# A change to a kernel

A Trainium2 kernel in raw Bass for eight cores. Each change is traced through the code before it is run; then its result is given, and at the end why.

## The inputs

From the reference program:

~~~python
kernel_name = 'mk_macaron_d2_jaxref_1024_b7f178'
~~~

The reference program's inputs, by name, type and shape, before any split over the cores:

~~~text
L0_attn_x: float32 [8, 2048, 1024]
L0_attn_W_qkv: float32 [3072, 1024]
L0_attn_W_o: float32 [1024, 1024]
L0_attn_b_o: float32 [1024]
L0_ffn_w1: float32 [4096, 1024]
L0_ffn_conv_w: float32 [4096, 1, 3]
L0_ffn_conv_b: float32 [4096]
L0_ffn_w2: float32 [1024, 4096]
L1_attn_Wq: float32 [512, 1024]
L1_attn_Wk: float32 [512, 1024]
L1_attn_Wv: float32 [512, 1024]
L1_attn_Wo: float32 [1024, 512]
L1_ffn_gate_W: float32 [8, 1024]
L1_ffn_expert_W: float32 [8, 1024, 1024]
L1_ffn_out_W: float32 [1024, 1024]
~~~

## The kernel

This version passes the check below. Parts that the changes do not touch are left out, as marked.

~~~python
import numpy as np
import ml_dtypes
from contextlib import ExitStack
import concourse.bass as bass
import concourse.mybir as mybir
from concourse.bass_utils import run_bass_kernel_spmd
F32 = mybir.dt.float32
BF16 = mybir.dt.bfloat16
I8 = mybir.dt.int8
I32 = mybir.dt.int32
F8 = mybir.dt.float8e4
AF = mybir.ActivationFunctionType
ALU = mybir.AluOpType
AX = mybir.AxisListType
T = 2048
T_ = T
D = 1024
DC = D // 128
HF = 4096
HC = HF // 128
NQ = 4
QT = T // NQ
NT = T // 128
KV = 512
KVC = KV // 128
# ... lines 26 to 34 left out
class EM:
# ... lines 36 to 41 left out
        self.own = {}
# ... lines 43 to 45 left out
    def emit(self, eng, fn, wait=(), inc=None, inc_n=1):
        wait = [t for t in wait if t is not None]
# ... lines 48 to 65 left out
    def go(self, eng, fn, wait=(), mark=True, dma=None):
# ... lines 67 to 81 left out
        elif mark:
            sem, n = self.own[eng], 1
# ... lines 84 to 95 left out
    def wait_only(self, eng, wait):
        w = [(s.h, int(v)) for (s, v) in (t for t in wait if t is not None) if v > 0]
        def run(engine, w=w):
            for h, v in w:
                engine.wait_ge(h, v)
        self.q[eng].append(run)
# ... lines 102 to 113 left out
def build_program():
# ... lines 115 to 167 left out
    with ctx:
        em = EM(nc, ctx)
# ... lines 170 to 180 left out
        Spe = em.sem("Spe")
        Sdv = em.sem("Sdv")
        Ssc = em.sem("Ssc")
        Sgp = em.sem("Sgp")
        Sst = em.sem("Sst")
        em.self_sems = {"vector": Sdv, "scalar": Ssc, "gpsimd": Sgp}
        em.own = {"vector": Sdv, "scalar": Ssc, "gpsimd": Sgp, "tensor": Spe}
# ... lines 188 to 211 left out
        def dma(ch, dst, src, wait=()):
# ... lines 213 to 217 left out
        def mm(out_ap, lhsT_ap, rhs_ap, start, stop, wait=(), inc=None,
               tile_position=None):
# ... lines 220 to 224 left out
        def tt(eng, out_ap, a_ap, b_ap, op, wait=(), inc=None):
            em.emit(eng, lambda e, o=out_ap, a=a_ap, b=b_ap, p=op:
                    e.tensor_tensor(o, a, b, p), wait=wait, inc=inc)
        def tsc(eng, out_ap, in_ap, s1, s2, op0, op1=None, wait=(), inc=None):
# ... lines 229 to 235 left out
        def stt(eng, out_ap, in0_ap, scal, in1_ap, op0, op1, wait=(),
                inc=None):
# ... lines 238 to 240 left out
        def cp(eng, out_ap, in_ap, wait=(), inc=None):
# ... lines 242 to 247 left out
        def red(eng, out_ap, in_ap, op, absval=False, wait=(), inc=None):
# ... lines 249 to 252 left out
        def recip(eng, out_ap, in_ap, wait=(), inc=None):
# ... lines 254 to 261 left out
        def transpose(out_ap, in_ap, ident, wait=(), inc=None):
# ... lines 263 to 265 left out
        def memset(eng, ap, val, wait=(), inc=None):
            em.emit(eng, lambda e, a=ap, v=val: e.memset(a, v),
                    wait=wait, inc=inc)
        ALL_CHAINS = [CHX, CST, CR, CDN] + CW + CQ + CG
        def guard():
            return [(Sdv, Sdv.c), (Ssc, Ssc.c), (Sgp, Sgp.c), (Spe, Spe.c)] + \
# ... lines 272 to 286 left out
        def barrier():
            for e in EM.ENGS:
                em.wait_only(e, guard())
# ... lines 290 to 299 left out
        def attn_l0(x_src, x_dst):
            barrier()
            with ExitStack() as actx:
                asb = lambda n, s, d: actx.enter_context(
                    nc.sbuf_tensor(uid(n), s, d))
                sps = [actx.enter_context(nc.psum_tensor(
                    uid("asps"), [128, 1024], F32)) for _ in range(2)]
                pps = actx.enter_context(nc.psum_tensor(
                    uid("apps"), [128, 512], F32))
                ups = [actx.enter_context(nc.psum_tensor(
                    uid("aups"), [128, 512], F32)) for _ in range(2)]
                jps = actx.enter_context(nc.psum_tensor(
                    uid("ajps"), [128, 512], F32))
                xln = asb("axln", [128, DC * T], BF16)
                vt = asb("avt", [128, NT * NH * 65], BF16)
                ao = asb("aao", [128, DC * T], BF16)
                qkb = asb("aqkb", [128, 2 * T], BF16)
                hd = asb("ahd", [128, 12 * T], BF16)
# ... lines 318 to 321 left out
                et = [asb("aet", [128, 1024], BF16) for _ in range(3)]
                big2 = sh_b
                wqk = [asb("awqk", [128, DC * 256], BF16) for _ in range(2)]
                lnb = sh_a
                mx = [asb("amx", [128, 128], F32) for _ in range(2)]
# ... lines 327 to 332 stand in the diff
                wo = hd[:, 8 * T:12 * T]
                stg = [big2[0:65, i * T:(i + 1) * T] for i in range(2)]
                rbc = [big2[:, (2 + i) * T:(3 + i) * T] for i in range(2)]
# ... lines 336 to 342 left out
                res = [lnb[:, i * 512:(i + 1) * 512] for i in range(8)] + \
                    [xln[:, i * 1024:(i + 1) * 1024].bitcast(F32)
# ... lines 345 to 350 left out
                kp = qkb[:, T:2 * T]
                def dsem(n):
                    s = em.sem(uid(n))
                    DMA_SEMS.append(s)
                    return s
                s_xq = [[dsem("axq") for _ in range(2)] for _ in range(2)]
                s_wv = dsem("awv")
                s_wqk = [dsem("awqk") for _ in range(2)]
                s_65 = [dsem("a65") for _ in range(3)]
                s_nm = [dsem("anm") for _ in range(2)]
                s_ao = [dsem("aao") for _ in range(2)]
                s_dn = [dsem("adn") for _ in range(2)]
                s_wo = dsem("awo")
                s_res = [dsem("ares") for _ in range(32)]
                def dget(sem, dst, src, wait=(), eng="sync"):
                    return em.go(eng, lambda e: e.dma_start(dst, src),
                                 wait=wait, dma=sem)
                def P(fn, wait=(), mark=True):
                    return em.go("tensor", fn, wait=wait, mark=mark)
                def V(fn, wait=()):
                    return em.go("vector", fn, wait=wait)
# ... lines 372 to 379 left out
                def after(n, fn):
                    later.append([n, fn])
                def tick():
                    for it in later:
                        it[0] -= 1
                    while later and later[0][0] <= 0:
                        later.pop(0)[1]()
                def load_wqk(t):
                    b = t % 2
                    for i in range(2):
                        tk["wqk", t] = dget(
# ... lines 391 to 395 left out
                            wait=[tk.get(("proj", t - 2))], eng="gpsimd")
                load_wqk(0)
                for dc in range(DC):
                    tk["wv"] = dget(s_wv, wv[:, dc * D:(dc + 1) * D],
# ... lines 400 to 403 left out
                    bass.AP(vt, 64, [[NT * NH * 65, 128], [65, NT * NH]]),
                    1.0))
                for b in range(3):
# ... lines 407 to 412 stand in the diff
                        tk["x", q, h] = dget(
                            s_xq[i][h],
                            v3(xq[i][:, h * 2048:(h + 1) * 2048], 4),
                            x_src[h * 512:(h + 1) * 512,
                                  q * QT:(q + 1) * QT]
                            .rearrange("(a p) t -> p a t", p=128),
                            wait=[tk.get(("xln", q - 2))])
                def ln_stats(q):
                    for r in range(4):
# ... lines 422 to 428 left out
                        for j in range(2):
                            f, l = (r == 0 and j == 0), (r == 3 and j == 1)
                            P(lambda e, i=i, j=j, f=f, l=l: e.matmul(
                                ups[0][:, :], ones_k[:, :],
                                xb[i][:, j * 512:(j + 1) * 512],
                                start=f, stop=l),
                              wait=[t1, t2, tk.get("u0f"), tk.get("u1f")],
                              mark=False)
                            t3 = P(lambda e, i=i, j=j, f=f, l=l: e.matmul(
                                ups[1][:, :], ones_k[:, :],
# ... lines 439 to 441 left out
                    tk["m"] = A(lambda e: e.copy(m_sb, ups[0][:, :]),
                                wait=[t3, tk.get("mf"), tk.get("mf2")])
                    t = A(lambda e: e.activation(v_sb, ups[0][:, :],
                                                 AF.Square),
                          wait=[tk.get("vf")])
                    tk["u0f"] = t
                    t = V(lambda e: e.scalar_tensor_tensor(
                        v_sb, ups[1][:, :], 1e-5, v_sb, ALU.add,
                        ALU.subtract), wait=[t])
                    tk["u1f"] = t
                    t = A(lambda e: e.activation(v_sb, v_sb, AF.Sqrt),
                          wait=[t])
                    tk["r"] = V(lambda e: e.reciprocal(r_sb, v_sb),
                                wait=[t])
                    tk["vf"] = tk["r"]
                def ln_apply(q):
# ... lines 458 to 469 left out
                    for h, c in ((0, c0), (1, c1)):
                        t = V(lambda e, h=h: e.tensor_tensor(
                            bass.AP(xln, h * 4 * T + q * QT,
                                    [[DC * T, 128], [T, 4], [1, 512]]),
                            half(h), rb, ALU.mult), wait=[c, tk["r"]])
                    tk["xln", q] = t
                def g_proj(t, order=None):
                    b = t % 2
                    n = 0
                    for w, i in order or [(w, i) for i in (1, 0)
                                          for w in range(4)]:
                        dst = (qp, kp)[i]
                        for dc in range(DC):
# ... lines 483 to 492 left out
                            if dc == DC - 1:
                                ta = A(lambda e, dst=dst, w=w: e.copy(
# ... lines 495 to 501 left out
                    for hh in range(2):
                        tk["q0", t] = G(lambda e, hh=hh: e.memset(
                            q65[b3][hh][64:65, :], 0.0),
                            wait=[tk.get(("pv", t - 3)), (Sgp, Sgp.c)])
                        for src, dst in ((kp, k65), (qp, q65)):
                            tk["65", t] = dget(
                                s_65[b3], dst[b3][hh][0:64, :],
                                src[hh * 64:(hh + 1) * 64, :],
                                wait=[ta, tk["k1"], tk.get(("pv", t - 3))])
# ... lines 511 to 537 left out
                def p1_end(t, part):
                    m = mx[t % 2]
                    b = t % 3
                    ta = V(lambda e: e.tensor_reduce(
# ... lines 542 to 544 left out
                        wait=[tk["u0f"], tk["u1f"], tk.get("nmf")])
                    tk["mxf", t] = ta
                    def fin():
                        tp = P(lambda e: e.transpose(
                            ups[0][0:16, 0:128], nm[:, :], ident_f[:, :]),
                            wait=[ta, tk["u0f"]])
                        tk["nmf"] = tp
                        i = part
                        tc = V(lambda e: e.tensor_scalar(
                            nmt[i][:, :], ups[0][0:16, 0:128], -1.0, None,
                            ALU.mult), wait=[tp, tk.get(("nmt", i))])
                        tk["u0f"] = tc
                        for hh in range(2):
                            d = q65[b][hh][64:65,
                                           part * 1024:(part + 1) * 1024]
                            tk["nmt", i] = dget(
# ... lines 561 to 565 left out
                    after(2, fin)
                def g_v():
                    n = 0
                    for ti in range(NT):
                        for vh in range(2):
                            s, o = (n // 2) % 2, (n % 2) * 512
                            for dc in range(DC):
                                tp = P(lambda e, dc=dc, s=s, o=o, ti=ti,
                                       vh=vh: e.matmul(
                                           sps[s][:, o:o + 512],
                                           xln[:, dc * T + ti * 128:
# ... lines 577 to 581 left out
                                       wait=[tk["wv"], tk.get(("sf", s, o)),
                                             tk["xln", ti // 4]]
                                       if dc == 0 else (),
                                       mark=(dc == DC - 1))
                                if dc == DC - 1:
                                    ta = A(lambda e, s=s, o=o, ti=ti, vh=vh:
                                           e.copy(
# ... lines 589 to 592 left out
                                                    [65, 8], [1, HD]]),
                                               v3(sps[s][:, o:o + 512], 8)),
                                           wait=[tp, tk["ones"]])
                                    tk["sf", s, o] = ta
# ... lines 597 to 606 stand in the diff
                        tp = P(lambda e, half=half, kt=kt: e.matmul(
                            sps[s][:, half * 512:(half + 1) * 512],
                            k65[b][hh][0:65, kt * 128:(kt + 1) * 128],
                            q65[b][hh][0:65, qb * 512:(qb + 1) * 512],
                            start=True, stop=True),
                            wait=[tk["65", t], tk["nm", t, qb // 2],
                                  tk.get(("sf", s, 0)),
                                  tk.get(("sf", s, 512))],
                            mark=(half == 1))
                    ta = A(lambda e: e.activation(
                        et[g % 3][:, :], sps[s][:, :], AF.Exp, scale=0.125),
                        wait=[tp, tk.get(("ef", g % 3))])
# ... lines 619 to 625 stand in the diff
                        pps[0:65, :], vt[:, (kt * NH + h) * 65:
                                         (kt * NH + h) * 65 + 65],
                        et[g % 3][:, half * 512:(half + 1) * 512],
                        start=(kt == 0), stop=(kt == NT - 1)),
                        wait=[tk["e", g], tk["vt"]] +
                             ([tk.get("pf")] if kt == 0 else []),
# ... lines 632 to 634 left out
                    if kt == NT - 1:
                        ta = A(lambda e: e.copy(
                            stg[hh][:, qb * 512:(qb + 1) * 512],
                            pps[0:65, :]),
# ... lines 639 to 647 stand in the diff
                    tk["stgf", hh] = tk["ao", t, hh] = dget(
                        s_ao[hh], ao[base:base + 64, t * T:(t + 1) * T],
                        stg[hh][0:64, :], wait=[ta, tk["xln", 3]])
                    d = dget(s_dn[hh], dn1.ap()[slot:slot + 1, :],
                             stg[hh][64:65, :], wait=[ta], eng="gpsimd")
                    tk["dnf", hh] = d
                    d = dget(s_dn[hh], dcol[:, hh * 16:(hh + 1) * 16],
                             bass.AP(dn1, slot * T, [[16, 128], [1, 16]]),
                             wait=[d], eng="gpsimd")
                    def inv():
                        tr = V(lambda e: e.reciprocal(
                            dcol[:, hh * 16:(hh + 1) * 16],
                            dcol[:, hh * 16:(hh + 1) * 16]), wait=[d])
                        d2 = dget(s_dn[hh],
                                  bass.AP(dn2, slot * T, [[16, 128],
                                                          [1, 16]]),
                                  dcol[:, hh * 16:(hh + 1) * 16],
                                  wait=[tr], eng="gpsimd")
                        tk["rb", hh] = dget(
                            s_dn[hh], rbc[t % 2][base:base + 64, :],
                            bass.AP(dn2, slot * T, [[0, 64], [1, T]]),
# ... lines 669 to 675 stand in the diff
                            ao[:, t * T:(t + 1) * T], rbc[t % 2],
# ... lines 677 to 683 stand in the diff
                def res_load(n):
                    qb, dc = idx[n]
                    rl[n] = dget(s_res[n], res[n],
                                 x_src[dc * 128:(dc + 1) * 128,
                                       qb * QT:(qb + 1) * QT],
                                 wait=[tk["r"], tk["proj", 7], tk["65", 7], tk["wo"]])
                def wo_mm(out, n, ec, first, last, wait):
                    qb, dc = idx[n]
                    return P(lambda e: e.matmul(
                        out, wo[:, ec * D + dc * 128:
                                ec * D + (dc + 1) * 128],
                        ao[:, ec * T + qb * 512:ec * T + (qb + 1) * 512],
                        start=(ec == first), stop=(ec == last)),
                        wait=wait, mark=(ec == last))
                def g_wo():
                    for n, (qb, dc) in enumerate(idx):
                        for ec in range(EA):
                            tp = wo_mm(jps[:, :], n, ec, 0, EA - 1,
                                       [tk["wo"], tk["norm", ec]] +
                                       ([tk["jf"]] if ec == 0 else []))
                            if ec < EA - 1:
                                yield
                        t = V(lambda e, n=n, dc=dc: e.scalar_tensor_tensor(
                            res[n], jps[:, :], bo_sb[:, dc:dc + 1], res[n],
# ... lines 708 to 713 stand in the diff
                ln_load(0)
                ln_load(1)
                pj0 = g_proj(0, [(w, i) for w in range(4) for i in (1, 0)])
                for q in range(4):
# ... lines 718 to 721 left out
                    if q > 0:
                        pull(pj0, 16)
                pull(pj0, 17)
                u, v, p = g_pass1(0), g_v(), g_proj(1)
                pull(v, 48)
                for g in range(64):
                    pull(u)
                    pull(v, 2)
                    pull(u)
                    pull(v, 2 if g % 4 else 1)
                    pull(p, 2 if g < 16 else 1)
                    tick()
                for z in (u, v, p):
                    pull(z)
                load_wqk(2)
                for t in range(8):
# ... lines 738 to 744 left out
                    elif t == 6:
                        p = g_wo()
                    while later and t == 0 and ("nm", 0, 1) not in tk:
                        tick()
                    scores(t, 0)
                    for g in range(64):
                        if g < 63:
                            scores(t, g + 1)
                        pull(u, 2)
                        values(t, g, 0)
# ... lines 755 to 771 stand in the diff
                                s_wo, wo[:, ec * D:(ec + 1) * D],
                                woT.ap()[ec * 128:(ec + 1) * 128, :],
                                wait=[tk["pv", 5]],
                                eng="gpsimd")
# ... lines 776 to 808 stand in the diff
            if not first:
                barrier()
            with ExitStack() as fctx:
                fsb = lambda n, s, d: fctx.enter_context(
# ... lines 813 to 827 left out
                xsc = [sh_b[:, i * DC * QT:(i + 1) * DC * QT]
# ... lines 829 to 844 left out
                TAIL = XI2 + 8192
# ... lines 846 to 855 left out
                res = [big[:, TAIL + 4096 + i * 512:
                           TAIL + 4096 + (i + 1) * 512] for i in range(4)]
                def dsem(n):
                    s = em.sem(uid(n))
                    DMA_SEMS.append(s)
                    return s
                s_xq = [dsem("sxq") for _ in range(2)]
                s_xh = dsem("sxh")
                s_w1 = [dsem("sw1") for _ in range(NW1)]
                s_w1st = [dsem("sw1s") for _ in range(NW1)]
                s_w2 = [dsem("sw2") for _ in range(4)]
                s_w2st = [dsem("sw2s") for _ in range(4)]
                s_ev = [dsem("sev") for _ in range(4)]
                s_res = [dsem("sres") for _ in range(4)]
                s_wf = [dsem("swf") for _ in range(8)] if first else []
                def dget(sem, dst, src, wait=(), eng="sync"):
                    return em.go(eng, lambda e: e.dma_start(dst, src),
                                 wait=wait, dma=sem)
                def T(fn, wait=(), mark=True):
                    return em.go("tensor", fn, wait=wait, mark=mark)
                def V(fn, wait=()):
                    return em.go("vector", fn, wait=wait)
# ... lines 878 to 972 left out
                def ln_tiny():
# ... lines 974 to 992 left out
                    t1 = V(lambda e: e.tensor_scalar(
                        st[:, 20:24], st[:, 4:8], 1.0 / 127.0, None,
                        ALU.mult), wait=[t])
                    t = V(lambda e: e.reciprocal(st[:, 8:12], st[:, 4:8]),
                          wait=[t])
                    ln["st"] = V(lambda e: e.scalar_tensor_tensor(
                        st[:, 16:20], st[:, 8:12], 127.0, st[:, 12:16],
                        ALU.mult, ALU.mult), wait=[t, t1])
# ... lines 1001 to 1036 left out
                def ln_steps(q):
                    def seq(*f):
                        def run():
                            for g in f:
                                g()
                        return run
# ... lines 1043 to 1065 left out
                def halo():
# ... lines 1067 to 1109 left out
                    t = V(lambda e: e.tensor_tensor(
                        hd, yab[0][0:nh, 192:192 + nh], ident_f[0:nh, 0:nh],
                        ALU.mult), wait=[t])
                    t = V(lambda e: e.tensor_reduce(
                        hst[:, 0:1], hd, axis=AX.X, op=ALU.add), wait=[t])
# ... lines 1115 to 1127 left out
                    ta = V(lambda e: e.tensor_reduce(
# ... lines 1129 to 1139 left out
                    t = V(lambda e: e.tensor_tensor(
                        hst[:, 1:2], hst[:, 1:2], hst[:, 3:4], ALU.mult),
                        wait=[ta, tr])
# ... lines 1143 to 1145 left out
                    t1 = V(lambda e: e.tensor_scalar(
                        hst[:, 5:6], hst[:, 1:2], 1.0 / 127.0, None,
                        ALU.mult), wait=[t])
                    t = V(lambda e: e.reciprocal(hst[:, 2:3], hst[:, 1:2]),
                          wait=[t])
                    t = V(lambda e: e.scalar_tensor_tensor(
                        hst[:, 4:5], hst[:, 2:3], 127.0, hst[:, 3:4],
                        ALU.mult, ALU.mult), wait=[t, t1])
# ... lines 1154 to 1175 left out
                def mean_of(part, cols, wsum, out, bk):
                    t = V(lambda e: e.tensor_reduce(
                        out[:, 3:4], part, axis=AX.X, op=ALU.add), wait=wsum)
# ... lines 1179 to 1181 left out
                    t = V(lambda e: e.tensor_scalar(
                        out[:, 0:1], bank[bk][:, 0:1], 1.0 / (HF * D), 1e-5,
                        ALU.mult, ALU.max), wait=[t])
# ... lines 1185 to 1325 left out
                def w1_item(q, hc):
# ... lines 1327 to 1369 left out
                    ta = A(lambda e: e.activation(
# ... lines 1371 to 1374 left out
                    t = V(lambda e: e.scalar_tensor_tensor(
                        y[:, 0:511], bank[b][:, 1:512],
                        cw2_sb[:, 3 * hc + 2:3 * hc + 3], y[:, 0:511],
                        ALU.mult, ALU.add), wait=[ta])
                    t = V(lambda e: e.scalar_tensor_tensor(
                        y[:, 1:512], bank[b][:, 0:511],
                        cw2_sb[:, 3 * hc:3 * hc + 1], y[:, 1:512],
                        ALU.mult, ALU.add), wait=[t])
# ... lines 1383 to 1407 left out
                def edges():
# ... lines 1409 to 1426 left out
                    for k in (2, 0):
# ... lines 1428 to 1430 left out
                        t = V(lambda e: e.tensor_tensor(ev4, ev4, t1v,
                                                        ALU.add), wait=[t])
# ... lines 1433 to 1468 left out
                def chain_tp(q):
# ... lines 1470 to 1487 left out
                    ch["sv"] = V(lambda e: e.tensor_scalar(
                        st3[:, 12:16], st3[:, 0:4], wst[:, 10:11], None,
                        ALU.mult), wait=[wtok["w2half"]])
# ... lines 1491 to 1565 left out
                rest = {}
                def res_load(q, half):
                    for j in range(4):
# ... lines 1569 to 1575 left out
                        rest[j] = dget(s_res[j], dst,
                                       x_src[dc * 128:(dc + 1) * 128,
                                             q * QT:(q + 1) * QT], wait=w,
# ... lines 1579 to 1582 left out
                def evict_sum(half):
                    for j in range(4):
# ... lines 1585 to 1591 left out
                        t = V(lambda e, j=j: e.tensor_tensor(
                            ev[j], bank[2 + j][:, :], ev[j], ALU.add),
                            wait=[t, rest[j]])
# ... lines 1595 to 1599 left out
                def evict(q, half):
# ... lines 1601 to 1603 left out
                    for j in range(4):
# ... lines 1605 to 1611 left out
                        t2 = G(lambda e, j=j: e.tensor_tensor(
                            ev[j], ev[j], res[j], ALU.add),
                            wait=[t, rest[j]])
# ... lines 1615 to 1621 left out
                if first:
# ... lines 1623 to 1642 left out
                    wtok["cw2"] = V(lambda e: e.tensor_scalar(
                        cw2_sb[:, :], cw_sb[:, :], wst[:, 0:1], None,
                        ALU.mult), wait=[wtok["w1mean"]])
# ... lines 1646 to 1698 left out
                for q in range(1, NQ + 1):
# ... lines 1700 to 1724 left out
                    if q <= 3:
                        do_w1()
                        do_w1()
                        if gen:
# ... lines 1729 to 1732 left out
                            wtok["w2half"] = V(lambda e: e.tensor_scalar(
                                wst[:, 10:11], wst[:, 8:9], 0.5 / 127.0,
                                None, ALU.mult), wait=[wtok["w2mean"]])
# ... lines 1736 to 1772 left out
                            at[it]()
        def precast(i):
            src, dst = PRE[i]
            tok = em.go("gpsimd", lambda e: e.dma_start(dst.ap(), src.ap()),
# ... lines 1777 to 1787 stand in the diff
                mb = [lctx.enter_context(nc.psum_tensor(
                    uid("mb"), [128, 512], F32)) for _ in range(4)]
                st = [lctx.enter_context(nc.psum_tensor(
                    uid("st"), [128, 512], F32)) for _ in range(2)]
                rs = [lctx.enter_context(nc.psum_tensor(
                    uid("rs"), [128, 512], F32)) for _ in range(2)]
                xq = [lsb("lx", [128, DC * QT], F32) for _ in range(3)]
# ... lines 1795 to 1805 stand in the diff
                v_sb = lsb("lv", [128, 512], F32)
                r_sb = lsb("lr", [128, 512], F32)
                gt_sb = lsb("lgt", [8, 512], F32)
                gw = gw_sb
                gtok = lsb("lgk", [128, 128], F32)
                mk = lsb("lmk", [128, 512], BF16)
# ... lines 1812 to 1816 left out
                am = xln
                ow = qk
                def dsem(n):
                    s = em.sem(uid(n))
                    DMA_SEMS.append(s)
                    return s
                s_x = [[dsem("lx") for _ in range(2)] for _ in range(3)]
                s_w = [dsem("lw") for _ in range(5)]
                s_o = dsem("lo")
                def dget(sem, dst, src, wait=()):
                    return em.go("sync", lambda e: e.dma_start(dst, src),
                                 wait=wait, dma=sem)
                def P(fn, wait=(), mark=True):
                    return em.go("tensor", fn, wait=wait, mark=mark)
                def V(fn, wait=()):
                    return em.go("vector", fn, wait=wait)
# ... lines 1833 to 1845 left out
                def x_load(q):
                    for h in range(2):
                        t = dget(s_x[q % 3][h],
                                 v3(xq[q % 3][:, h * 2048:(h + 1) * 2048],
                                    4),
# ... lines 1851 to 1858 stand in the diff
                    tk[key] = dget(sem, v3(dst, a), src.ap().rearrange(
                        "(a p) m -> p a m", p=128), wait=[pre[src.name]])
                tk["ow"], tk["e0"] = early["ow"], early["e0"]
                x_load(0)
                w_load("e1", s_w[2], xs[1][:, :], e1b, DC)
                x_load(1)
                for i, s in enumerate((wqb, wkb, wvb)):
                    w_load(("wp", i), s_w[3], wp[i][:, :], s, DC)
                w_load("wo", s_w[4], wo[:, :], wob, KVC)
# ... lines 1868 to 1871 left out
                for dc in range(DC):
                    t = P(lambda e, dc=dc: e.matmul(
# ... lines 1874 to 1879 left out
                tk["gwc"] = V(lambda e: e.tensor_tensor(
                    v3(gw[:, :], DC), v3(gw[:, :], DC),
                    bass.AP(gtok, 0, [[128, 128], [0, DC], [1, NE]]),
                    ALU.add), wait=[t])
                tk["rsf"] = [t]
                def g_fuse(ei):
                    for k in range(DC):
                        for h in range(2):
                            b, ps, fr = bank()
                            for c in range(DC):
                                tp = P(lambda e, c=c, k=k, h=h, ps=ps:
# ... lines 1891 to 1912 left out
                            yield
                    tk["xsf", ei] = [tp]
                    tk["owf"] = [tp]
                def g_stats(q, rdst, rfree):
                    x = xq[q % 3]
                    for r in range(5):
                        if r < 4:
                            i = r % 2
                            src = x[:, r * 1024:(r + 1) * 1024]
                            ta = A(lambda e, i=i, src=src: e.copy(
# ... lines 1923 to 1976 left out
                def g_prep_m(q, s):
# ... lines 1978 to 2027 left out
                    t = V(lambda e: e.tensor_reduce(
                        col(72), e48, axis=AX.X, op=ALU.add), wait=[t])
                    t = V(lambda e: e.tensor_scalar(
                        col(76), col(72), 0.3, None, ALU.mult), wait=[t])
                    t = V(lambda e: e.tensor_tensor(
                        c48, e48, bc(76), ALU.is_gt), wait=[t])
                    t = V(lambda e: e.tensor_reduce(
                        col(80), c48, axis=AX.X, op=ALU.add), wait=[t])
                    tr = V(lambda e: e.reciprocal(col(84), col(72)))
                    tr = V(lambda e: e.tensor_tensor(
                        col(84), col(84), col(64), ALU.mult), wait=[tr])
# ... lines 2039 to 2050 left out
                    t0 = V(lambda e: e.tensor_tensor(
                        col(88), col(88), col(84), ALU.mult), wait=[t0])
# ... lines 2053 to 2134 left out
                def g_attn(q):
                    tk["abusy"] = True
                    for i, dst, fk in ((0, qT, "qTf"), (1, kT, "kTf")):
                        for kc in range(KVC):
                            b, ps, fr = bank()
                            for k in range(DC):
                                tp = P(lambda e, k=k, i=i, kc=kc, ps=ps:
# ... lines 2142 to 2148 left out
                                       wait=[tk["xln", k], tk["wp", 2]] +
# ... lines 2150 to 2197 left out
                    if q < 3:
# ... lines 2199 to 2214 left out
                        yield
                    tkt = tp
                    for jc in range(KVC):
                        b, ps, fr = bank()
                        first = True
                        if q > 0:
                            for lc in range(KVC):
                                P(lambda e, lc=lc, jc=jc, ps=ps, f=first:
                                  e.matmul(
                                      ps[:, :],
                                      S_bf[:, lc * KV + jc * 128:
                                           lc * KV + (jc + 1) * 128],
# ... lines 2227 to 2231 left out
                        for j in range(4):
                            tp = P(lambda e, j=j, jc=jc, ps=ps, f=first:
# ... lines 2234 to 2247 left out
                        yield
# ... lines 2249 to 2251 left out
                    if q < 3:
                        for lc in range(KVC):
                            b, ps, fr = bank()
                            for ti in range(4):
                                tp = P(lambda e, lc=lc, ti=ti, ps=ps:
# ... lines 2257 to 2261 left out
                                           start=(ti == 0), stop=(ti == 3)),
                                       wait=[tk["kt"]] + fr
                                       if ti == 0 else (),
                                       mark=(ti == 3))
# ... lines 2266 to 2273 stand in the diff
                                    wait=[tp] + tk["S"])
                            bf[b] = [t]
                            ts = A(lambda e, lc=lc, d=d: e.copy(
                                S_bf[:, lc * KV:(lc + 1) * KV], d),
                                wait=[t, ty])
                            if lc % 2 == 1:
                                yield
# ... lines 2281 to 2283 left out
                    for dc in range(DC):
                        b, ps, fr = bank()
                        for kc in range(KVC):
                            tp = P(lambda e, kc=kc, dc=dc, ps=ps: e.matmul(
                                ps[:, :],
                                wo[:, kc * D + dc * 128:
                                   kc * D + (dc + 1) * 128],
                                yT[:, kc * 512:(kc + 1) * 512],
                                start=(kc == 0), stop=(kc == KVC - 1)),
                                wait=[tk["y"], tk["wo"]] + fr
                                if kc == 0 else (),
                                mark=(kc == KVC - 1))
                        x = xq[q % 3][:, dc * 512:(dc + 1) * 512]
                        t = V(lambda e, ps=ps, x=x: e.tensor_tensor(
                            x, ps[:, :], x, ALU.add),
# ... lines 2299 to 2301 left out
                        if dc % 2 == 1:
                            yield
                    tk["kTf"] = [tp]
                def run(main, *preps):
                    todo = list(preps)
                    for _ in main:
                        while todo:
# ... lines 2309 to 2312 left out
                    for p in todo:
                        for _ in p:
                            pass
                def idle(n):
                    for _ in range(n):
                        yield
                p0 = g_prep_m(0, 0)
                for n, _ in enumerate(g_fuse(0)):
# ... lines 2321 to 2384 left out
def kernel(**inputs):
    maps = _host_inputs(inputs)
    nc = build_program()
    res = run_bass_kernel_spmd(nc, maps, core_ids=list(range(8)))
# ... lines 2389 to 2391 left out
~~~

## The check

Each version is built for the chip and then run in the instruction-level simulator with its race detector on. The run must end, and the outputs must be finite and agree with the reference within bounds. A version can fail by a data race, a semaphore race, a deadlock, NaN or inf, wrong values, a read of memory that it has not written, or a refusal by the build. The simulator fills memory that was never written with NaN and refuses most reads of bytes that still belong to an earlier tile. The race detector takes semaphore waits and drains, with what follows from them, as order. Queue order serves between TensorE's matmuls and transposes, except in the row-tile case below; on another engine it does not order a compute instruction's write after an earlier compute instruction's read, whatever the distance. It also counts as data races, when nothing orders them, two engines on one PSUM bank and 32-partition quadrant, reads included; two matmuls from different row tiles of one tiling mode into one bank and quadrant; and two Pool instructions in which different Q7 cores both read or both write the same 16 partitions, the cores being counted from each operand's start partition. A wait on an engine's compute instruction covers its earlier compute instructions. Most reads of SBUF or PSUM bytes last written under another tensor's name are refused, padding included.

## Change 1, to the kernel above

~~~diff
--- before.py
+++ after.py
@@ -327,6 +327,7 @@
                 nm = asb("anm", [128, 16], F32)
                 nmt = [asb("anmt", [16, 128], BF16) for _ in range(2)]
                 dcol = asb("adcol", [128, 32], BF16)
+                sel = asb("asel", [65, 256], BF16)
                 xq = [ao[:, i * 2 * T * 2:(i + 1) * 2 * T * 2].bitcast(F32)
                       for i in range(2)]
                 wv = big2
@@ -407,6 +408,10 @@
                     for hh in range(2):
                         tk["k1"] = V(lambda e, b=b, hh=hh: e.memset(
                             k65[b][hh][64:65, :], 1.0))
+                V(lambda e: e.memset(sel[:, :], 0.0))
+                V(lambda e: e.memset(sel[64:65, 0:64], 1.0),
+                  wait=[(Sdv, Sdv.c)])
+                tk["sel"] = V(lambda e: e.memset(sel[64:65, 192:256], 1.0))
                 def ln_load(q):
                     i = q % 2
                     for h in range(2):
@@ -597,10 +602,12 @@
                                     tk["vt"] = ta
                                 yield
                             n += 1
-                def seq(g):
+                def seq(t, g):
+                    if t == 7:
+                        return (g // 8) % 2, g // 16, g % 8
                     return g // 32, (g // 8) % 4, g % 8
                 def scores(t, g):
-                    hh, qb, kp = seq(g)
+                    hh, qb, kp = seq(t, g)
                     b, s = t % 3, g % 2
                     for half in range(2):
                         kt = 2 * kp + half
@@ -619,7 +626,7 @@
                     tk["sf", s, 0] = tk["sf", s, 512] = ta
                     tk["e", g] = ta
                 def values(t, g, half):
-                    hh, qb, kp = seq(g)
+                    hh, qb, kp = seq(t, g)
                     h = 2 * t + hh
                     kt = 2 * kp + half
                     tp = P(lambda e: e.matmul(
@@ -639,9 +646,43 @@
                             wait=[tp, tk.get(("stgf", hh)),
                                   tk.get(("dnf", hh))])
                         tk["pf"] = ta
-                        if qb == 3:
+                        if t == 7:
+                            last_pair(hh, qb, ta)
+                            if hh == 1 and qb == 3:
+                                tk["pv", t] = tp
+                        elif qb == 3:
                             tk["pv", t] = tp
                             denominators(t, hh, ta)
+                def last_pair(hh, qb, ta):
+                    base = hh * 64
+                    c = slice(qb * 512, (qb + 1) * 512)
+                    o = ao[:, 7 * T + qb * 512:7 * T + (qb + 1) * 512]
+                    r = rbc[1][:, c]
+                    tk["ao7", qb, hh] = dget(
+                        s_ao[hh], ao[base:base + 64,
+                                     7 * T + qb * 512:7 * T + (qb + 1) * 512],
+                        stg[hh][0:64, c], wait=[ta, tk["xln", 3]])
+                    tk["st7", qb, hh] = ta
+                    if hh == 0:
+                        return
+                    def inv():
+                        for h in range(2):
+                            tp = P(lambda e, h=h: e.matmul(
+                                ups[0][:, :], sel[:, h * 128:(h + 1) * 128],
+                                stg[h][0:65, c], start=(h == 0),
+                                stop=(h == 1)),
+                                wait=[tk["st7", qb, h], tk["u0f"],
+                                      tk["sel"]], mark=(h == 1))
+                        tk["u0f"] = tk["r7"] = V(
+                            lambda e: e.reciprocal(r, ups[0][:, :]),
+                            wait=[tp, tk["norm", 5]])
+                    def norm():
+                        tk["n7", qb] = V(lambda e: e.tensor_tensor(
+                            o, o, r, ALU.mult),
+                            wait=[tk["r7"], tk["ao7", qb, 0],
+                                  tk["ao7", qb, 1]])
+                    after(1, inv)
+                    after(3, norm)
                 def denominators(t, hh, ta):
                     base = hh * 64
                     slot = (t % 2) * 2 + hh
@@ -669,7 +710,7 @@
                             wait=[d2, tk.get(("norm", t - 2))],
                             eng="gpsimd")
                         if hh == 1:
-                            after(18 if t < 7 else 4, norm)
+                            after(18, norm)
                     def norm():
                         tk["norm", t] = V(lambda e: e.tensor_tensor(
                             ao[:, t * T:(t + 1) * T],
@@ -677,7 +718,7 @@
                             ALU.mult),
                             wait=[tk["rb", 0], tk["rb", 1],
                                   tk["ao", t, 0], tk["ao", t, 1]])
-                    after(18 if t < 7 else 5, inv)
+                    after(18, inv)
                 EA = 5
                 idx = [(qb, dc) for qb in range(4) for dc in range(DC)]
                 rl = {}
@@ -708,6 +749,33 @@
                             ALU.add, ALU.add), wait=[tp, rl[n]])
                         tk["jf"] = tk["res", n] = t
                         yield
+                rt = {}
+                def g_rest():
+                    n = 0
+                    for qb in range(4):
+                        while (("n7", qb) not in tk or
+                               ("norm", 6) not in tk or
+                               ("res", 31) not in tk):
+                            yield
+                        for dc in range(DC):
+                            i = n % len(rings)
+                            for ec in range(EA, DC):
+                                tp = wo_mm(rings[i], n, ec, EA, DC - 1,
+                                           [tk["n7", qb] if ec == 7
+                                            else tk["norm", ec]] +
+                                           ([rt.get(i)] if ec == EA
+                                            else []))
+                                if ec < DC - 1:
+                                    yield
+                            t = V(lambda e, i=i, n=n: e.tensor_tensor(
+                                res[n], rings[i], res[n], ALU.add),
+                                wait=[tp, tk["res", n]])
+                            rt[i] = t
+                            dget(s_res[n], x_dst[dc * 128:(dc + 1) * 128,
+                                                 qb * QT:(qb + 1) * QT],
+                                 res[n], wait=[t], eng="gpsimd")
+                            n += 1
+                            yield
                 def pull(g, n=1):
                     for _ in range(n):
                         next(g, None)
@@ -755,17 +823,24 @@
                         values(t, g, 1)
                         if t < 6:
                             pull(p, 2 if g % 8 == 0 else 1)
-                        elif t == 7 or g >= 12:
-                            pull(p, 2 if t == 6 else 1)
+                        elif t == 6:
+                            pull(p, 2 if g >= 12 else 0)
+                        elif g < 40:
+                            pull(p, 2 if g % 5 < 2 else 1)
+                        else:
+                            if g == 40:
+                                for _ in p:
+                                    pass
+                                rings = [ups[1][:, :], jps[:, :]]
+                                rt[0], rt[1] = tk["u1f"], tk["jf"]
+                                rest = g_rest()
+                            pull(rest, 2)
                         tick()
                     pull(u)
                     if t < 6:
                         pull(p)
                     tick()
                     tick()
-                    if t == 7:
-                        for _ in p:
-                            pass
                     if t == 5:
                         for ec in range(DC):
                             tk["wo"] = dget(
@@ -776,33 +851,10 @@
                         for n in range(32):
                             res_load(n)
                 while later:
+                    pull(rest, 3)
                     tick()
-                rings = [sps[0][:, 0:512], sps[0][:, 512:1024],
-                         sps[1][:, 0:512], sps[1][:, 512:1024], pps[:, :],
-                         ups[0][:, :], ups[1][:, :], jps[:, :]]
-                rt = [tk["sf", 0, 0], None, tk["sf", 1, 0], None, tk["pf"],
-                      tk["u0f"], tk["u1f"], tk["jf"]]
-                def wo_rest(n, ecs):
-                    i = n % 8
-                    for ec in ecs:
-                        tp = wo_mm(rings[i], n, ec, ecs0, DC - 1,
-                                   [tk["norm", ec]] +
-                                   ([rt[i]] if ec == ecs0 else []))
-                    return tp
-                ecs0 = EA
-                for n in range(8):
-                    wo_rest(n, range(ecs0, DC - 1))
-                for n, (qb, dc) in enumerate(idx):
-                    i = n % 8
-                    tp = wo_rest(n, range(ecs0, DC) if n >= 8
-                                 else [DC - 1])
-                    t = V(lambda e, i=i, n=n: e.tensor_tensor(
-                        res[n], rings[i], res[n], ALU.add),
-                        wait=[tp, tk["res", n]])
-                    rt[i] = t
-                    dget(s_res[n], x_dst[dc * 128:(dc + 1) * 128,
-                                         qb * QT:(qb + 1) * QT],
-                         res[n], wait=[t])
+                for _ in rest:
+                    pass
         NW1 = 7
         stored = {}
         def ffn(x_src, x_dst, first):
@@ -1777,11 +1829,7 @@
                         dma=s_pre)
             pre[dst.name] = tok
         def layer1(x_src, x_dst):
-            own = [(Sdv, Sdv.c), (Ssc, Ssc.c), (Spe, Spe.c)]
-            for e in ("tensor", "scalar", "vector"):
-                em.wait_only(e, own)
-            for e in ("gpsimd", "sync"):
-                em.wait_only(e, own + [(Sgp, Sgp.c)])
+            barrier()
             with ExitStack() as lctx:
                 lsb = lambda n, s, d: lctx.enter_context(
                     nc.sbuf_tensor(uid(n), s, d))
@@ -1795,11 +1843,11 @@
                 wf = [lsb("lwf", [128, DC * D], BF16) for _ in range(2)]
                 wp = [lsb("lwp", [128, DC * KV], BF16) for _ in range(3)]
                 wo = lsb("lwo", [128, KVC * D], BF16)
-                S_sb = lsb("ls", [128, KVC * KV], F32)
                 xs = [sh_b, lsb("lxs", [128, 2 * DC * QT], BF16)]
                 xln = lsb("lxln", [128, DC * QT], BF16)
                 cb = [lsb("lc", [128, 512], F32) for _ in range(3)]
                 qk = sh_a[:, :].bitcast(BF16)
+                S_sb = lsb("ls", [128, KVC * KV], F32)
                 S_bf = lsb("lsbf", [128, KVC * KV], BF16)
                 sq = [lsb("lsq", [128, 2048], BF16) for _ in range(2)]
                 m_sb = lsb("lm", [128, 512], F32)
@@ -1851,8 +1899,7 @@
                                  x_src[h * 512:(h + 1) * 512,
                                        q * QT:(q + 1) * QT]
                                  .rearrange("(a p) t -> p a t", p=128),
-                                 wait=[tk.get(("out", q - 3))] +
-                                 stored["x", q])
+                                 wait=[tk.get(("out", q - 3))])
                         for i in range(4):
                             tk["x", q, h * 4 + i] = t
                 def w_load(key, sem, dst, src, a):
@@ -2266,8 +2313,7 @@
                             d = S_sb[:, lc * KV:(lc + 1) * KV]
                             if q == 0:
                                 t = V(lambda e, d=d, ps=ps: e.tensor_copy(
-                                    d, ps[:, :]), wait=[tp] +
-                                    stored["x", 3])
+                                    d, ps[:, :]), wait=[tp])
                             else:
                                 t = V(lambda e, d=d, ps=ps: e.tensor_tensor(
                                     d, d, ps[:, :], ALU.add),
~~~

### Trace

1. The hunks in order.
- New SBUF tile `sel` [65, 256] bf16.
- Three VectorE memsets of `sel`; token `tk["sel"]`.
- `seq(t, g)`: for t = 7 the heads alternate every 8 steps; used by `scores` and `values`.
- `last_pair`: DMA `stg[hh][0:64, c]` to `ao` on `s_ao[hh]`; two matmuls into `ups[0]`; `reciprocal` into `rbc[1]`; multiply on `ao`.
- `after` delays in `denominators` fixed at 18.
- `g_rest`: matmuls ec 5..7 into `rings`, add into `res[n]`, store on the gpsimd queue with `s_res[n]`.
- Main loop: drain of `p` and start of `rest` at t = 7, g = 40; rings `ups[1]`, `jps`.
- Old tail removed.
- `layer1`: own waits replaced by `barrier()`; `S_sb` moved; `stored["x", …]` waits removed.

2. The memsets of `sel`. Memset A writes `sel[:, :]`, all 65 partitions by 256 columns. Memset B writes `sel[64:65, 0:64]` with `wait=[(Sdv, Sdv.c)]`; the argument is evaluated after A was emitted, so it holds A's count. Memset C writes `sel[64:65, 192:256]` with no wait of its own. Is C's overwrite of A's bytes ordered? B's wait sits on the VectorE queue in front of B, and C follows B on that queue, so C comes after the wait for A. B and C write disjoint columns. Readers wait on `tk["sel"]`, which is C, and a wait on an engine's compute instruction covers its earlier compute instructions. The body of `em.go`, which may add waits through `self_sems`, is left out. The overlap is closed by B's wait.

3. `seq(7, g)`. g = 0..7 gives (0, 0); g = 8..15 gives (1, 0); g = 16..23 gives (0, 1); g = 56..63 gives (1, 3). `kt == NT - 1` falls at kp = 7, half = 1, so `last_pair` runs at g = 7, 15, …, 63. `scores` waits on `tk["nm", t, qb // 2]` and now reaches qb = 2 at g = 32 instead of 16, so `scores` needs no token earlier than before. `pps` reuse stays under `tk.get("pf")`.

4. `stg` reuse at t = 7. The copy into `stg[hh]` waits on `("stgf", hh)` and `("dnf", hh)`. `denominators(6, 1)` is called at g = 63 of t = 6 and sets both at once; the first copy into `stg[1]` at t = 7 is g = 15. `last_pair` does not update them, but each (hh, qb) column block is written once in t = 7, so no copy overwrites bytes its DMA or matmul reads.

5. Semaphore `s_ao[hh]`. Let the t = 6 DMA bring `s_ao[hh]` to c. Each DMA adds 16. `last_pair` then issues four more, with tokens c+16, c+32, c+48, c+64 for qb = 0..3. The first waits on `ta`, whose copy waited on `stgf` = c, so it follows the t = 6 DMA's completion. The DMA for qb = 1 has `wait=[ta, tk["xln", 3]]`, where `ta` is the ScalarE copy at g = 23 (hh = 0) or g = 31 (hh = 1). Is that DMA ordered after the qb = 0 DMA's completion, or after the wait for c+16?
- The only wait on c+16 is in `norm`: `wait=[tk["r7"], tk["ao7", qb, 0], tk["ao7", qb, 1]]`, on VectorE.
- The copy waits on `tp` (TensorE), and on `stgf` and `dnf`, which still hold the t = 6 values; `last_pair` does not update them.
- A chain from `norm` to the copy has to go through TensorE waiting on a VectorE token at or after `norm(0)`.

6. When `norm(0)` is emitted. `after(1, inv)` and `after(3, norm)` are appended at g = 15. `tick` pops only from the head of `later`. From `denominators(6, 1)`: `after(18, inv)` at g = 63 of t = 6, one tick at g = 63, two after the loop, leaving 15, so it fires at the tick of g = 14 of t = 7 (other queued `fin` items come from `p1_end` of earlier passes). It appends `after(18, norm)` for t = 6, which fires near g = 32. The items of g = 15 stand behind it, so `inv(0)` and `norm(0)` are emitted only near g = 32.

7. The consequence for `s_ao[0]`. The DMA (qb 0, hh 0) is emitted at g = 7, the DMA (qb 1, hh 0) at g = 23, and the VectorE wait for c+16 near g = 32. No engine waits on `s_ao[0] >= c+16` before g = 23, so nothing in the printed lines orders the second DMA after the first one's completion or after that wait. Even without the delay of step 6, TensorE's waits on `tk["jf"]` would be the only route. The Trainium skill, DMA: Bandwidth & Descriptors, states that two DMAs in flight on one semaphore can fill a count with the later DMA's increments, and that completion is not FIFO per issuing engine. So the wait `s_ao[0] >= c+16` can be met by a mix of increments from both DMAs. The DMA branch of `em.go` is left out; the printed callers pass such waits by hand (`stgf`, `("norm", t - 2)`). The same holds for `s_ao[1]` at g = 15 and 31. This is a semaphore race, present on every schedule.

8. The closure `tk["r7"]`. With the delay, `inv(0)`, `norm(0)`, `inv(1)`, `norm(1)` still pop in order, so each `norm` reads its own reciprocal's token. No mix-up arises.

9. The selector matmul. lhsT `sel[:, 0:128]` has ones at row 64, columns 0..63; `sel[:, 128:256]` has ones at local columns 64..127. The sum gives head 0's denominator on partitions 0..63 and head 1's on 64..127, matching `ao`. Both operands are bf16 over 65 partitions, provided `sh_b` is bf16; its declaration is left out. The output is one bank, with `start` on h = 0 only. `ups[0]` reuse waits on `tk["u0f"]`.

10. `reciprocal(r, ups[0])`. One PSUM input, SBUF output. `r` is `rbc[1]`, the same destination kind as the printed `reciprocal` on bf16 `dcol`. It overwrites `rbc[1]`, last read by norm 5, under `tk["norm", 5]`. It and the adds from `jps`/`ups[1]` are all VectorE, and TensorE writes other banks meanwhile.

11. `g_rest`. At g = 40 `p` is drained, so `("res", 31)` and the final `jf` exist; `rest` is defined before `while later`. Ring reuse waits on `rt[i]`. The store reuses `s_res[n]` after the load on it was waited through `res[n]`'s chain. The load was issued from sync and the store now from gpsimd, one DMA at a time per semaphore; no printed line breaks here.

12. `layer1`. `barrier()` waits on `guard()` for every engine; it covers the compute semaphores and chains, and the remainder of its list is left out. Whether it includes the stores behind `stored["x", q]` cannot be read. This comes after the attention in any case. Moving `S_sb` leaves the total unchanged; `sel` adds 512 bytes per partition, and the total cannot be formed.

13. Weighing. The memset overlap closes with B's wait, and the data paths close with their tokens. The open fault is step 7: several DMAs on `s_ao[hh]` with an intermediate wait that is unordered against the later DMA's increments. The detector could also report it as an unordered read of `ao` in `norm`, but the wait value itself is the first ambiguous event. The forecast is a semaphore race in the last attention pair.

Verdict before the run: it fails with a semaphore race (chance of passing: 22 in 100).

### Result

The version failed with a semaphore race.

~~~text
SemaphoreRace: DVE (I-18499) waits for semaphore $172 aao_110 >= 128, which can be met by SP (I-26617) (incremented it to 128) and also by SP (I-26621) (incremented it to 144): on hardware the wait may pass after either.
~~~

## Trying a fix

Steps 5 and 7 found this. Seven earlier DMAs leave `aao_110` at c = 112; DVE's wait for 128 is `norm(0)`'s, SP's increments to 128 and 144 are the qb = 0 and qb = 1 DMAs of `last_pair`. Each must follow its predecessor's completion.

~~~diff
--- before.py
+++ after.py
@@ -662,5 +662,7 @@
                         s_ao[hh], ao[base:base + 64,
                                      7 * T + qb * 512:7 * T + (qb + 1) * 512],
-                        stg[hh][0:64, c], wait=[ta, tk["xln", 3]])
+                        stg[hh][0:64, c],
+                        wait=[ta, tk["xln", 3],
+                              tk.get(("ao7", qb - 1, hh))])
                     tk["st7", qb, hh] = ta
                     if hh == 0:
~~~

SP now waits for the previous block's full count before issuing the next DMA on that head's semaphore, so every later increment follows the counted ones, through 176. The qb = 0 lookup gives None, which the wait lists already accept. The awaited DMA stands earlier on the queue, so no cycle arises, and no semaphore or space is added. The remaining risk is a hidden second fault in `g_rest`, the selector path or the changed `layer1` start. Chance of passing: 82 in 100.

The patched version stopped with an error in the simulator.

~~~text
RuntimeError: Attempt to update semaphore #177 ares_115 in software dma but it must start at 0 and instead its value is 16
~~~

### A second try, on top of the first

The simulator reached a different error and no longer reports the race on `aao_110`; the first fault is gone and this one, independent of it, shows. A software DMA updates `ares_115`, and its semaphore must start at 0 there, but holds 16. `s_res[n]` gets its first 16 from `res_load`, whose `dget` uses the default engine sync, the hardware path. The change's store in `g_rest` reuses `s_res[n]` with `eng="gpsimd"`, the software path, for 32. The removed tail stored from sync. The repair must keep both DMAs of each `s_res[n]` on one path. Returning the store to sync needs no new semaphores and leaves the loads alone. The printed DMAs on `s_dn` and `s_wo` all use gpsimd, and those on `s_ao` all use sync, so none mixes paths.

~~~diff
--- before.py
+++ after.py
@@ -776,5 +776,5 @@
                             dget(s_res[n], x_dst[dc * 128:(dc + 1) * 128,
                                                  qb * QT:(qb + 1) * QT],
-                                 res[n], wait=[t], eng="gpsimd")
+                                 res[n], wait=[t])
                             n += 1
                             yield
~~~

Load and store on `s_res[n]` are then both hardware DMAs, as in the passing kernel. The new risk is sync's queue order: a store now stands ahead of later `last_pair` DMAs. It waits only on an add that needs its own block's `n7`, whose DMAs were emitted earlier, so no cycle forms. What remains is a hidden fault in the new start of `layer1` or in values. Chance of passing: 82 in 100.

The patched version passed the check.

The pass confirms both edits together; the patched version was not run on a chip. It cures both faults. It gives up overlap of successive DMAs on one `s_ao[hh]`, and the stores' move to the gpsimd queue. Two wordings are too strong. "Each must follow its predecessor's completion": separate semaphores would also serve. "The repair must keep both DMAs of each `s_res[n]` on one path": the store could instead have a semaphore starting at 0.

## Why change 1 failed

The Trainium skill, DMA: Bandwidth & Descriptors, gives the first rule: a later DMA's increments can fill an earlier one's count on a shared semaphore. Before the change `stgf` was each `s_ao` DMA's own token, so the next copy and DMA followed its completion. A chip could multiply stale `ao` bytes if the first DMA lagged (not run).

The second rule is the simulator's: the first software DMA on a semaphore must find it at 0. That page's "must be 0 at first DMA use" is weaker here, since the first DMA on each `s_res[n]`, the load, did find 0. That load on sync had raised it before the software store, and no run shows what a chip would do with that. Before the change load and store both used sync.

The trace in hindsight. Steps 5 to 7 decided the first fault and hold. The unnamed c is 112. Step 6 recounts: 18 − 1 − 2 = 15 ticks, firing at g = 14, then `norm` for t = 6 at g = 32. Step 7 rested on the left-out DMA branch of `em.go`; the message shows that it added no covering wait. Step 11 is wrong where it says "no printed line breaks here": it saw the load on sync and the store on gpsimd with one semaphore, but checked only that one DMA at a time used it. Step 13 therefore named one open fault where there were two. Steps 2, 9 and 12 also rested on left-out lines; the patched version keeps that code and passed, which settles them for the checker only.

To carry over. When a change splits one DMA into several on the same semaphore and waits on an intermediate count while a later one may be in flight, check that each later DMA is issued only after a wait for the earlier one's full count, or has its own semaphore. A token such as `stgf` protects only while the new code keeps updating it. When a DMA moves to the gpsimd queue, check also that no sync DMA has already raised its semaphore.
